# A change to a kernel

A Trainium2 kernel in raw Bass for eight cores. Each change is traced through the code before it is run; then its result is given, and at the end why.

## The inputs

The reference program's inputs, by name, type and shape, before any split over the cores:

~~~text
x: float32 [2, 512, 1024]
ctx_4096: float32 [2, 1024, 1024]
L0_attn_Wq: float32 [1024, 1024]
L0_attn_Wk: float32 [1024, 1024]
L0_attn_Wv: float32 [1024, 1024]
L0_attn_Wo: float32 [1024, 1024]
L0_xattn_x1_scale: float32 [1]
L0_xattn_x1_zp: float32 [1]
L0_xattn_x2_scale: float32 [1]
L0_xattn_x2_zp: float32 [1]
L0_ffn_gate_w: float32 [2752, 1024]
L0_ffn_up_w: float32 [2752, 1024]
L0_ffn_down_w: float32 [1024, 2752]
L0_ffn_gate_a: float32 [16, 1024]
L0_ffn_gate_b: float32 [2752, 16]
L0_ffn_up_a: float32 [16, 1024]
L0_ffn_up_b: float32 [2752, 16]
L0_ffn_down_a: float32 [16, 2752]
L0_ffn_down_b: float32 [1024, 16]
~~~

## The kernel

This version passes the check below. Parts that the changes do not touch are left out, as marked.

~~~python
import numpy as np
import concourse.bass as bass
from concourse import mybir
F32 = mybir.dt.float32
F32R = mybir.dt.float32r
BF16 = mybir.dt.bfloat16
FP16 = mybir.dt.float16
ALU = mybir.AluOpType
ACT = mybir.ActivationFunctionType
AX = mybir.AxisListType
NCORES = 8
P = 128
BATCH, SEQ, D = 2, 512, 1024
NK = D // P
KC = SEQ // P
NH, HD = 32, 32
HG = P // HD
NG = NH // HG
HALF = 512
HH = HALF // HD
# ... lines 21 to 25 left out
SM_SCALE = np.float32(1.0) / np.sqrt(np.float32(HD))
# ... lines 27 to 29 left out
KCH = 4
NB = (FH + HALF - 1) // HALF
LASTW = FH - (NB - 1) * HALF
DW = D + RANK
DCOL = ((0, 346, 346), (346, 348, 348), (694, 346, 330))
# ... lines 35 to 41 stand in the diff
def _ffn_chunks():
    order, gate, up, down = [], {}, {}, {}
    n = NATT
    for b in range(NB):
        if b < NB - 1:
# ... lines 47 to 60 left out
FFN, GATE, UP, DOWN = _ffn_chunks()
NCH = NATT + len(FFN)
# ... lines 63 to 65 left out
LOW = ["G" if c in (0, 1, O0 + 1, O0 + 2, O0 + 3) else "V" for c in range(NCH)]
RAW_CYCLE = ["e4", "b1", "e0", "e1", "e2", "e3", "b2", "b3", "e5", "e6", "e7", "b4", "b0"]
def raw_slot(c):
    return f"b{c % BASE_RAW}" if c < NATT else RAW_CYCLE[(c - NATT) % len(RAW_CYCLE)]
RAW_USERS = {}
for _c in range(NCH):
    RAW_USERS.setdefault(raw_slot(_c), []).append(_c)
# ... lines 73 to 82 stand in the diff
WARM = (70, 20, 65)
def at_slot(i, lag):
    n = (i - lag) // HG
    return n if (i - lag) % HG == 0 and 0 <= n < NG else None
def scored(i):
    first = i - SCORE_LAG
    return (first, first + 1) if first % 2 == 0 and 0 <= first < NH else ()
def loaded_count(c):
# ... lines 91 to 97 stand in the diff
    return used_count(PROJ.index((kind, h, 1)), t)
def wait(eng, sem, count):
    if count > 0:
        eng.wait_ge(sem, count)
class Memory:
    def __init__(self, nc, start):
        self.nc, self.top = nc, start
    def new(self, name, shape, dt):
        size = int(np.prod(shape[1:])) * (2 if dt in (BF16, FP16) else 4)
        at = self.top
        self.top += -(-size // 32) * 32
        return self.nc.alloc_sbuf_tensor_at(name, shape, dt, offset=at), at
    def over(self, at, name, shape, dt):
        return self.nc.alloc_sbuf_tensor_at(name, shape, dt, offset=at)
def build_program(nc):
# ... lines 113 to 124 left out
    mem = Memory(nc, 1152)
    xT_hi, at_region = mem.new("xT_hi", [P, NK, SEQ], F32R)
    xT_lo, _ = mem.new("xT_lo", [P, NK, SEQ], F32R)
    vp = [None, None]
    vp[0], _ = mem.new("vp0", [P, KC, HH, 3 * HD], BF16)
    k_rot, at_keys = mem.new("k_rot", [P, 2, SEQ], F32)
    kT_hi, _ = mem.new("kT_hi", [P, 2, SEQ], F32R)
    kT_lo, _ = mem.new("kT_lo", [P, 2, SEQ], F32R)
    vp[1], at_v1 = mem.new("vp1", [P, KC, HH, 3 * HD], BF16)
    NCR = 3
    c_raw = [mem.over(at_keys + 4 * D * i, f"c_raw{i}", [P, D], F32) for i in range(NCR)]
    assert at_keys + 4 * D * NCR <= at_v1
    ext_raw = [mem.over(at_region + 4 * SLOT * i, f"ext_raw{i}", [P, SLOT], F32) for i in range(EXT_RAW)]
    ext_lo = [mem.over(at_region + 4 * SLOT * i, f"ext_lo{i}", [P, SLOT], F32R) for i in range(EXT_RAW)]
# ... lines 139 to 151 stand in the diff
    db_raw = mem.over(at_q2 + 16 * HALF, "db_raw", [R3, D], F32)
    db_st = mem.over(at_q2 + 16 * HALF + 4 * D, "db_st", [R3, D], F32R)
    qT_hi, at_qT = mem.new("qT_hi", [P, NG, P], F32R)
    qT_lo, at_qT_lo = mem.new("qT_lo", [P, NG, P], F32R)
    x3T_hi = mem.over(at_qT, "x3T_hi", [P, NK, P], F32R)
    x3T_lo = mem.over(at_qT_lo, "x3T_lo", [P, NK, P], F32R)
    NPT = 3
# ... lines 159 to 165 stand in the diff
    t_st = mem.over(at_pT + 12 * NK * R3, "t_st", [R3, P], F32R)
    assert 12 * NK * R3 + 4 * P <= 4 * NPT * KC * P + 4 * NPROB * SEQ
    rope, at_rope = mem.new("rope", [P, 2, 2, HALF], F32)
    gb_raw = [mem.over(at_rope + 8 * HALF * i, f"gb_raw{i}", [R3, 2, HALF], F32) for i in range(2)]
    xres, _ = mem.new("xres", [P, D], F32)
    attn, at_attn = mem.new("attn", [P, D], F32)
    xn = mem.over(at_attn, "xn", [P, D], F32)
    angles = mem.over(at_attn, "angles", [P, 2, KC, HG, HD], F32)
    sil = mem.over(at_attn, "sil", [P, HALF], F32)
    hid = mem.over(at_attn + 4 * HALF, "hid", [P, HALF], F32)
    aT_hi, at_aT = mem.new("aT_hi", [P, NK, P], F32R)
    aT_lo, at_aT_lo = mem.new("aT_lo", [P, NK, P], F32R)
    NHT = HALF // P
    hT_hi = mem.over(at_aT, "hT_hi", [P, 2, NHT, P], F32R)
    hT_lo = mem.over(at_aT_lo, "hT_lo", [P, 2, NHT, P], F32R)
    colsum, _ = mem.new("colsum", [P, D], F32)
    rope_k, at_rope_k = mem.new("rope_k_sb", [P, 2, SEQ], F32)
    code = mem.over(at_rope_k, "code", [P, D], BF16)
    q1T = mem.over(at_rope_k + 2 * D, "q1T", [P, NK, P], BF16)
    tab, _ = mem.new("tab_sb", [P, P + 2 * HD + 2 * KC * HD], F32)
    ident_b, _ = mem.new("ident_b", [P, P], BF16)
    ones, _ = mem.new("ones", [P, P], BF16)
    t2, _ = mem.new("t2", [P, R3], F32)
    t2_st, _ = mem.new("t2_st", [R3, P], F32R)
    scal, _ = mem.new("scal", [P, 13], F32)
    stats, _ = mem.new("stats", [P, KC + 2, 2, 6], F32)
    mv, _ = mem.new("mv", [P, KC + 2, 2], F32)
    var, _ = mem.new("var", [P, KC + 2], F32)
    dev, _ = mem.new("dev", [P, KC + 2], F32)
    rstd, _ = mem.new("rstd", [P, KC + 2], F32)
    newt, _ = mem.new("newt", [P, KC + 2], F32)
    neg_max, _ = mem.new("neg_max", [P, NH], F32)
    sums, _ = mem.new("sums", [P, NH], F32)
    rinv, _ = mem.new("rinv", [P, NH], F32)
    warm, _ = mem.new("warm", [P, 2], F32)
    eps, _ = mem.new("eps", [P, 1], F32)
    shift, _ = mem.new("shift", [P, KC + 2], F32)
    ident = tab[:, 0:P]
# ... lines 204 to 207 left out
    bank = [nc.alloc_psum_tensor(f"bank{i}", [P, HALF], F32) for i in range(8)]
# ... lines 209 to 218 left out
    def width(c):
        if c < NATT:
            return KCH * HALF
        kind, b, _ = FFN[c - NATT]
        return {"g": KCH * HALF, "u": KCH * HALF, "gu": KCH * 2 * LASTW}.get(kind, 2 * DW)
    def chunk_source(c):
        if c < NATT:
            return watt[c]
        kind, b, i = FFN[c - NATT]
        if kind in "gu" and kind != "gu":
# ... lines 229 to 243 left out
    x_turned, x_hi_made, x_lo_made = sem("x_turned"), sem("x_hi_made"), sem("x_lo_made")
    rope_ab, rope_c = sem("rope_ab"), sem("rope_c")
    angles_made, angles_turned, rope_k_made, keys_made, k_swapped, k_sin, k_cos, k_sum, k_hi, k_lo = (sem(n) for n in (
        "angles_made", "angles_turned", "rope_k_made", "keys_made", "k_swapped", "k_sin", "k_cos", "k_sum", "k_hi", "k_lo"))
    rope_turned, rope_hi, rope_lo = sem("rope_turned"), sem("rope_hi"), sem("rope_lo")
    v1_made, v_rest, v2_made, v3_made = (sem(n) for n in ("v1_made", "v_rest", "v2_made", "v3_made"))
    c_scaled, c_clipped, c_coded = sem("c_scaled"), sem("c_clipped"), sem("c_coded")
    score_done, max_made, exp_done = sem("score_done"), sem("max_made"), sem("exp_done")
    p_turned, p_hi_made, p_lo_made, av_done = (sem(n) for n in ("p_turned", "p_hi_made", "p_lo_made", "av_done"))
    rinv_made, o_summed, o_normed = sem("rinv_made"), sem("o_summed"), sem("o_normed")
    a_turned, a_hi_made, a_lo_made = sem("a_turned"), sem("a_hi_made"), sem("a_lo_made")
# ... lines 255 to 267 left out
    S_BANK = [4, 5]
    O_BANK = 7
    Y_BANK = [2, 3]
    C_BANK = [0, 1]
    D_BANK = [5, 6, 7]
    L_BANK = [5, 6, 0]
    H_BANK = 4
# ... lines 275 to 281 stand in the diff
        return 2 * (b % 2) + (b < NB - 1)
    def block_width(b):
        return HALF if b < NB - 1 else LASTW
    block = nc.Block()
    with block:
        @block.sync
        def _(sp):
            def load_chunk(c):
                s = raw_slot(c)
                n = RAW_USERS[s].index(c)
                if n > 0:
                    sp.wait_ge(*chunk_done(RAW_USERS[s][n - 1]))
                elif s[0] == "e":
                    i = int(s[1:])
                    if i <= 3:
                        sp.wait_ge(keys_made, NG)
                    if i in (3, 4):
                        sp.wait_ge(av_done, HH)
                    elif i == 5:
                        sp.wait_ge(score_done, NH)
# ... lines 302 to 309 stand in the diff
                    at = slice(2 * P * (pair % 2), 2 * P * (pair % 2 + 1))
                    for i in range(2):
                        sp.dma_start(raw(c)[:, 8 * P * i:8 * P * (i + 1)].rearrange("p (k c) -> p k c", k=KCH),
                                     watt[K0 + 2 * (pair // 2) + i][:, :, at]).then_inc(raw_loaded[s], 16)
                elif src is not None:
                    sp.dma_start(raw(c)[:, 0:width(c)], src.rearrange("p k c -> p (k c)")).then_inc(raw_loaded[s], 16)
                else:
                    _, b, i = FFN[c - NATT]
                    m = NHT * b + 2 * i
                    sp.dma_start(raw(c)[:, :].rearrange("p (m c) -> p m c", m=2),
                                 wdown[m:m + 2].rearrange("m p c -> p m c")).then_inc(raw_loaded[s], 16)
            def load_context(i):
                wait(sp, c_coded, i - NCR + 1)
                sp.dma_start(c_raw[i % NCR][:, :], ctx_in[i]).then_inc(c_loaded[i % NCR], 16)
            def load_gu_b(b):
                n = block_width(b)
                if b < 2:
                    sp.wait_ge(rope_turned, 2)
                else:
                    sp.wait_ge(gb_lo, b - 1)
                sp.dma_start(gb_raw[b % 2][:, :, 0:n], gu_b[:, :, b * HALF:b * HALF + n]).then_inc(gb_loaded[b % 2], 16)
            for t in range(KC):
                for h in range(2):
                    cols = slice(h * HALF, (h + 1) * HALF)
                    sp.dma_start((xtile[t] if t else xres)[:, cols], x_in[t][:, cols]).then_inc(x_loaded[t][h], 16)
                if t == 1:
                    sp.dma_start(tab[:, :], tab_in).then_inc(tab_loaded, 16)
                    load_chunk(0)
# ... lines 338 to 354 stand in the diff
            after_attention = NATT + RAW_CYCLE.index("e6")
            for c in range(NATT, NCH):
                if c == after_attention:
                    sp.wait_ge(av_done, NH)
                    sp.dma_start(a_raw[:, :, :], gu_a).then_inc(a_loaded, 16)
                if c == NATT + len(RAW_CYCLE):
                    sp.wait_ge(prod_done, 2)
                    sp.dma_start(db_raw[:, :], down_b).then_inc(db_loaded, 16)
                for b in range(2, NB):
                    if c == min(GATE[b] - 8 + len(RAW_CYCLE), NCH - 1):
                        load_gu_b(b)
                load_chunk(c)
            for i, j in enumerate(LAST_BANKS):
                at, _, n = DCOL[j]
                sp.wait_ge(y_done, i + 1)
                sp.dma_start(out[:, at:at + n], xres[:, at:at + n]).then_inc(stored, 16)
            sp.wait_ge(stored, 16 * len(DCOL))
        @block.tensor
        def _(pe):
            def weights_hi(c):
                pe.wait_ge(*high_count(c))
# ... lines 376 to 390 left out
            def project(c, t, parts=(0, 1, 2)):
                kind, h, i = PROJ[c]
                dst = bank[Q_BANK[h] if kind == "q" else t][:, :]
                last = product(c, dst, lambda k: xT_hi[:, KCH * i + k, t * P:(t + 1) * P],
                               lambda k: xT_lo[:, KCH * i + k, t * P:(t + 1) * P], HALF, i == 0, i == 1, parts)
                if 2 in parts:
                    last.then_inc(used, 1)
            def turn_x(t):
                for h in range(2):
                    pe.wait_ge(ln_x[t % 2], 2 * (t // 2) + h + 1)
                    wait(pe, x_lo_made, 2 * (t - 2) + h + 1 if t >= 2 else 0)
                    for k in range(KCH):
                        last = pe.transpose(bank[X_BANK[t % 2][h]][:, k * P:(k + 1) * P],
                                            xtile[t][:, (KCH * h + k) * P:(KCH * h + k + 1) * P], ident)
                    last.then_inc(x_turned, 1)
            def project_keys(g, quarter):
                c = K0 + g // 2
                if quarter == 0:
                    weights_hi(c)
                    if g < 2:
# ... lines 411 to 417 stand in the diff
                n = len(steps) // QUARTERS
                for j in range(n * quarter, n * (quarter + 1)):
                    w, x, k = steps[j]
                    if j == 2 * NK:
                        weights_lo(c)
                    last = pe.matmul(bank[g % 2][:, :], w[:, k, P * (g % 2):P * (g % 2 + 1)], x[:, k, :],
                                     start=(j == 0), stop=(j == len(steps) - 1))
                if quarter == QUARTERS - 1:
                    last.then_inc(keys_made, 1)
            def turn_angles():
                pe.wait_ge(angles_made, 2)
                for i in range(2):
                    for t in range(KC):
                        last = pe.transpose(bank[5 + i][:, t * P:(t + 1) * P],
                                            angles[:, i, t, :, :].rearrange("p j d -> p (j d)"), ident)
                    last.then_inc(angles_turned, 1)
            def turn_rope(h):
                pe.wait_ge(rope_ab, h + 1)
                pe.wait_ge(rope_c, h + 1)
                for g in range(HALF // P):
                    last = pe.transpose(bank[Q_BANK[h]][:, g * P:(g + 1) * P],
                                        rope[:, h, 0, g * P:(g + 1) * P], ident)
                last.then_inc(rope_turned, 1)
            def score(pair):
                g = pair[0] // HG
# ... lines 443 to 448 stand in the diff
                        rows = slice(HD * (i % HG), HD * (i % HG + 1))
                        last = pe.matmul(bank[S_BANK[i % 2]][:, :], q[rows, g, :], k[rows, g % 2, :],
                                         start=(n == 0), stop=(n == 2))
                        if n == 2:
                            last.then_inc(score_done, 1)
            def turn_prob(i):
                pe.wait_ge(exp_done, i + 1)
# ... lines 456 to 462 stand in the diff
                last.then_inc(p_turned, 1)
            def attend(i):
                if i == 0:
                    pe.wait_ge(v3_made, 2 * KC)
# ... lines 467 to 469 left out
                if i % HG == 0:
                    wait(pe, o_summed, i // HG)
                dst = bank[O_BANK][:, 3 * HD * (i % HG):3 * HD * (i % HG + 1)]
                for c in range(KC):
                    high = (pT_hi, 3 * HD)
                    low = (pT_lo, 2 * HD)
                    for part, n in ((high, low) if c == 0 else (low, high)):
                        last = pe.matmul(dst[:, 0:n], part[:, i % NPT, c * P:(c + 1) * P], vp[i // HH][:, c, i % HH, 0:n],
                                         start=(c == 0 and n == 3 * HD), stop=(c == KC - 1 and n == 3 * HD))
# ... lines 479 to 486 stand in the diff
                if g == 0:
                    pe.wait_ge(v_rest, 2 * KC)
                for h in range(2):
                    c, k = O0 + 2 * (g // KCH) + h, g % KCH
                    if k == 0:
                        weights_hi(c)
                        weights_lo(c)
                    hi, lo = weights(c, HALF)
                    for part, (a, w) in enumerate(((aT_hi, hi), (aT_lo, hi), (aT_hi, lo))):
                        last = pe.matmul(bank[Y_BANK[h]][:, :], a[:, g, :], w[:, k, :], start=(g == 0 and part == 0),
                                         stop=(g == NG - 1 and part == 2))
# ... lines 498 to 517 left out
            for pair in ((0, 1), (2, 3)):
                for c in range(2):
                    for t in pair:
                        pe.wait_ge(x_hi_made, 2 * t + PROJ[c][2] + 1)
                        weights_hi(c)
                        project(c, t, (0,))
                        pe.wait_ge(x_lo_made, 2 * t + PROJ[c][2] + 1)
                        project(c, t, (1,))
                for c in range(2):
                    for t in pair:
# ... lines 528 to 560 stand in the diff
                    pe.wait_ge(c_coded, NK)
                    pe.wait_ge(exp_done, NH)
                    column_sums(0, 0)
                if i in OUT_SLOT:
                    output_product(OUT_SLOT.index(i))
# ... lines 566 to 625 left out
            def turn_hidden(b):
                pe.wait_ge(hid_made, b + 1)
                wait(pe, h_lo_made, b)
# ... lines 629 to 633 left out
            def turn_t2():
                pe.wait_ge(t2_made, 1)
                pe.transpose(bank[H_BANK][0:R3, 0:P], t2[:, :], ident).then_inc(t2_turned, 1)
            def lora_term(j):
                at, _, n = DCOL[j]
                pe.matmul(bank[L_BANK[j]][:, 0:n], t2_st[:, :], db_st[:, at:at + n],
                          start=(j == 2), stop=True).then_inc(lora_done, 1)
            def down(b, between=None):
                tiles = -(-block_width(b) // P)
                for first in range(0, tiles, 2):
                    c = DOWN[b] + first // 2
                    pair = range(first, min(first + 2, tiles))
# ... lines 646 to 649 left out
                    for i, (n, m, j) in enumerate(steps):
# ... lines 651 to 661 left out
                        at, cols, _ = DCOL[j]
# ... lines 663 to 685 left out
        def _(act):
            def split_high(c):
                s = raw_slot(c)
                act.wait_ge(raw_loaded[s], loaded_count(c))
                if c >= NW:
                    act.wait_ge(*chunk_done(c - NW))
                nc.scalar.activation(w_hi[:, c % NW, 0:width(c)], raw(c)[:, 0:width(c)], ACT.Copy).then_inc(w_hi_made, 1)
# ... lines 693 to 710 left out
            def x_high(t):
                for h in range(2):
                    act.wait_ge(x_turned, 2 * t + h + 1)
                    nc.scalar.activation(xT_hi[:, KCH * h:KCH * (h + 1), t * P:(t + 1) * P],
                                         bank[X_BANK[t % 2][h]][:, :].rearrange("p (k t) -> p k t", k=KCH),
                                         ACT.Copy).then_inc(x_hi_made, 1)
            def rope_high(h):
                act.wait_ge(rope_turned, h + 1)
                nc.scalar.activation(qT_hi[:, KCH * h:KCH * (h + 1), :],
                                     bank[Q_BANK[h]][:, :].rearrange("p (g t) -> p g t", g=KCH),
                                     ACT.Copy).then_inc(rope_hi, 1)
            def keys_high(g):
                act.wait_ge(k_sum, g + 1)
                wait(act, score_done, HG * (g - 1))
                nc.scalar.activation(kT_hi[:, g % 2, :], bank[g % 2][:, :], ACT.Copy).then_inc(k_hi, 1)
            def value_first(v):
                h, t = v // KC, v % KC
                act.wait_ge(used, project_count("v", h, t))
                nc.scalar.activation(vp[h][:, t, :, 0:HD],
                                     bank[t][:, :].rearrange("p (h d) -> p h d", d=HD), ACT.Copy).then_inc(v1_made, 1)
# ... lines 731 to 734 left out
            def exponent(i):
                act.wait_ge(max_made, i + 1)
                wait(act, p_turned, i - NPROB + 1)
                nc.scalar.activation(prob[:, i % NPROB, :], bank[S_BANK[i % 2]][:, :], ACT.Exp, bias=neg_max[:, i:i + 1],
                                     accum_out=sums[:, i:i + 1]).then_inc(exp_done, 1)
            def prob_high(i):
                act.wait_ge(p_turned, i + 1)
                wait(act, av_done, i - NPT + 1)
                nc.scalar.activation(pT_hi[:, i % NPT, :], bank[p_bank(i)][:, :], ACT.Copy,
                                     scale=P_SCALE).then_inc(p_hi_made, 1)
            def attn_high(g):
                act.wait_ge(a_turned, g + 1)
                nc.scalar.activation(aT_hi[:, g, :], bank[a_bank(g)][:, 0:P], ACT.Copy).then_inc(a_hi_made, 1)
            act.wait_ge(const_made, 1)
            act.wait_ge(eps_made, 1)
            nc.scalar.activation(warm[:, 0:1], warm[:, 1:2], ACT.Sqrt)
            root(1, 0, 2)
            normalise(1)
            x_high(0)
            x_high(1)
            split_high(1)
            root(2, 2, 2)
            normalise(3)
            act.wait_ge(tab_loaded, 16)
            nc.scalar.activation(ident_b[:, :], ident, ACT.Copy)
            x_high(2)
            x_high(3)
# ... lines 762 to 805 stand in the diff
            root(3, KC)
            for j in range(2, 4):
                split_quarter(NATT + 2, j)
            for h in range(2):
                act.wait_ge(col_done, h + 1)
                nc.scalar.activation(colsum[:, h * HALF:(h + 1) * HALF], bank[S_BANK[h]][:, :], ACT.Copy).then_inc(col_made, 1)
            act.wait_ge(code_affine, 1)
            cols = slice(HALF, D)
            nc.scalar.activation(xn[:, cols], bank[Y_BANK[1]][:, :], ACT.Identity, scale=CSC, bias=CBI).then_inc(code_scaled, 1)
            act.wait_ge(code_turned, 1)
            nc.scalar.activation(q1T[:, 0:KCH, :], bank[6][:, :].bitcast(BF16)[:, 0:HALF].rearrange("p (k t) -> p k t", k=KCH),
                                 ACT.Copy).then_inc(q1_out[0], 1)
            act.wait_ge(a_loaded, 16)
            nc.scalar.activation(a_hi[:, :, :], a_raw[:, :, :], ACT.Copy).then_inc(ga_hi, 1)
            split_high(NATT + 3)
            def lora_high(b):
# ... lines 822 to 827 left out
                nc.scalar.activation(gb_st[b % 2][:, :, 0:n], gb_raw[b % 2][:, :, 0:n], ACT.Copy).then_inc(gb_hi, 1)
            root(4, KC + 1)
            nc.scalar.activation(warm[:, 0:1], warm[:, 1:2], ACT.Silu)
            for h in range(2):
                act.wait_ge(x3_turned, h + 1)
                nc.scalar.activation(x3T_hi[:, KCH * h:KCH * (h + 1), :],
                                     bank[4 + h][:, :].rearrange("p (k t) -> p k t", k=KCH), ACT.Copy).then_inc(x3_hi_made, 1)
# ... lines 835 to 837 left out
            nc.scalar.activation(t_st[:, :], bank[6][0:R3, 0:P], ACT.Copy).then_inc(t_hi, 1)
            lora_high(1)
            def silu(b):
                act.wait_ge(used, used_count(GATE[b] + 1))
                wait(act, hid_made, b)
# ... lines 843 to 854 left out
            for c in range(NATT + NW, NCH + NW):
# ... lines 856 to 864 left out
                if c == GATE[2] + NW:
                    act.wait_ge(db_loaded, 16)
                    nc.scalar.activation(db_st[:, :], db_raw[:, :], ACT.Copy).then_inc(db_hi, 1)
# ... lines 868 to 870 left out
            nc.scalar.activation(t2[:, :].rearrange("p (c r) -> p c r", c=3)[:, :, 0:RANK],
                                 bank[D_BANK[2]][:, cols - RANK:cols].unsqueeze(1).broadcast_to([P, 3, RANK]),
                                 ACT.Copy).then_inc(t2_made, 1)
            act.wait_ge(t2_turned, 1)
            nc.scalar.activation(t2_st[:, :], bank[H_BANK][0:R3, 0:P], ACT.Copy).then_inc(t2_hi, 1)
        @block.gpsimd
        def _(pool):
            def split_low(c):
                if LOW[c] == "G":
                    pool.wait_ge(*high_count(c))
                    n = width(c)
                    nc.gpsimd.tensor_tensor(low(c)[:, 0:n], raw(c)[:, 0:n], w_hi[:, c % NW, 0:n].bitcast(F32),
                                            ALU.subtract).then_inc(low_made["G"], 1)
# ... lines 884 to 886 left out
            def keys_sine(g):
                pool.wait_ge(k_swapped, g + 1)
                if g == 0:
                    pool.wait_ge(rope_k_made, 2)
                nc.gpsimd.tensor_tensor(k_rot[:, g % 2, :], k_rot[:, g % 2, :], rope_k[:, 1, :], ALU.mult).then_inc(k_sin, 1)
            def value_third(v):
                h, t = v // KC, v % KC
                pool.wait_ge(v2_made, v + 1)
                nc.gpsimd.tensor_tensor(vp[h][:, t, :, 2 * HD:3 * HD],
                                        rope[:, v % 4 // 2, v % 2, :].rearrange("p (h d) -> p h d", d=HD),
# ... lines 897 to 905 stand in the diff
                if g in (2, 4, 6):
                    pool.wait_ge(o_normed, g - 1)
                    split_low(O0 + g // 2)
        @block.vector
        def _(dve):
# ... lines 911 to 915 left out
            def split_low(c):
                if LOW[c] == "V":
                    dve.wait_ge(*high_count(c))
                    n = width(c)
                    nc.vector.tensor_tensor(low(c)[:, 0:n], raw(c)[:, 0:n], w_hi[:, c % NW, 0:n].bitcast(F32),
                                            ALU.subtract).then_inc(low_made["V"], 1)
            def norm_stats(n, src, h):
                return nc.vector.bn_stats(stats[:, n, h, :], src[:, h * HALF:(h + 1) * HALF])
            def norm_root(k, n, m=1):
                at = slice(n, n + m)
# ... lines 926 to 936 left out
                else:
                    link(nc.vector.tensor_tensor(newt[:, at], rstd[:, at], rstd[:, at], ALU.mult))
                    link(nc.vector.tensor_tensor(newt[:, at], newt[:, at], var[:, at], ALU.mult))
                link(nc.vector.tensor_scalar(newt[:, at], newt[:, at], -0.5, 1.5, ALU.mult, ALU.add))
            def norm_scale(n, m=1):
                return nc.vector.tensor_tensor(rstd[:, n:n + m], rstd[:, n:n + m], newt[:, n:n + m], ALU.mult)
            def normalise(n, dst, src):
                for h in range(2):
                    cols = slice(h * HALF, (h + 1) * HALF)
                    nc.vector.tensor_scalar(dst[:, cols], src[:, cols], mv[:, n, 0:1], rstd[:, n:n + 1],
                                            ALU.subtract, ALU.mult).then_inc(ln_x[0], 1)
            def x_low(t):
                for h in range(2):
                    dve.wait_ge(x_hi_made, 2 * t + h + 1)
                    dst = (slice(None), slice(KCH * h, KCH * (h + 1)), slice(t * P, (t + 1) * P))
                    nc.vector.tensor_tensor(xT_lo[dst], bank[X_BANK[t % 2][h]][:, :].rearrange("p (k t) -> p k t", k=KCH),
# ... lines 953 to 960 stand in the diff
                nc.vector.tensor_tensor(a, src, cos_q.unsqueeze(1).broadcast_to([P, HH, HD]), ALU.mult)
                half = HD // 2
                for to, frm in ((0, half), (half, 0)):
                    last = nc.vector.tensor_tensor(b[:, :, to:to + half], src[:, :, frm:frm + half],
                                                   sin_q[:, to:to + half].unsqueeze(1).broadcast_to([P, HH, half]), ALU.mult)
                last.then_inc(rope_ab, 1)
            def rope_low(h):
                dve.wait_ge(rope_hi, h + 1)
                at = slice(KCH * h, KCH * (h + 1))
                nc.vector.tensor_tensor(qT_lo[:, at, :], bank[Q_BANK[h]][:, :].rearrange("p (g t) -> p g t", g=KCH),
                                        qT_hi[:, at, :].bitcast(F32), ALU.subtract).then_inc(rope_lo, 1)
            def keys_swap(g):
                dve.wait_ge(keys_made, g + 1)
                if g == 0:
                    dve.wait_ge(rope_k_made, 2)
                nc.vector.stream_shuffle(k_rot[:, g % 2, :], bank[g % 2][:, :], swap).then_inc(k_swapped, 1)
                dve.wait_ge(k_swapped, g + 1)
                nc.vector.tensor_tensor(bank[g % 2][:, :], bank[g % 2][:, :], rope_k[:, 0, :], ALU.mult).then_inc(k_cos, 1)
# ... lines 979 to 982 left out
            def keys_low(g):
                dve.wait_ge(k_hi, g + 1)
                nc.vector.tensor_tensor(kT_lo[:, g % 2, :], bank[g % 2][:, :], kT_hi[:, g % 2, :].bitcast(F32),
                                        ALU.subtract).then_inc(k_lo, 1)
            def value_parts(v):
                h, t = v // KC, v % KC
# ... lines 989 to 994 stand in the diff
                nc.vector.tensor_copy(vp[h][:, t, :, HD:2 * HD], rest).then_inc(v2_made, 1)
            def context_codes(i):
                dve.wait_ge(c_scaled, i + 1)
                nc.vector.tensor_scalar(c_raw[i % NCR][:, :], c_raw[i % NCR][:, :], 0.0, QMAX, ALU.max, ALU.min).then_inc(c_clipped, 1)
# ... lines 999 to 1001 left out
            def maximum(i):
                dve.wait_ge(score_done, i + 1)
                nc.vector.tensor_reduce(neg_max[:, i:i + 1], bank[S_BANK[i % 2]][:, :], AX.X, ALU.max,
                                        negate=True).then_inc(max_made, 1)
# ... lines 1006 to 1009 left out
            def attn_sums(g):
                dve.wait_ge(av_done, HG * (g + 1))
                nc.vector.tensor_reduce(attn[:, g * P:(g + 1) * P].rearrange("p (j d) -> p j d", d=HD),
                                        bank[O_BANK][:, 0:3 * P].rearrange("p (j c d) -> p j d c", c=3, d=HD),
                                        AX.X, ALU.add).then_inc(o_summed, 1)
            def attn_norm(g):
                heads = slice(HG * g, HG * (g + 1))
                dve.wait_ge(o_summed, g + 1)
                dve.wait_ge(rinv_made, g + 1)
                dst = attn[:, g * P:(g + 1) * P].rearrange("p (j d) -> p j d", d=HD)
                nc.vector.scalar_tensor_tensor(out=dst, in0=dst, scalar=1.0 / P_SCALE,
                                               in1=rinv[:, heads].unsqueeze(2).broadcast_to([P, HG, HD]),
# ... lines 1022 to 1039 stand in the diff
                    attn_norm(group)
                if at_slot(i, QUARTERS) is not None:
                    keys_sum(at_slot(i, QUARTERS))
            def attn_low(g):
                dve.wait_ge(a_hi_made, g + 1)
                nc.vector.tensor_tensor(aT_lo[:, g, :], bank[a_bank(g)][:, 0:P], aT_hi[:, g, :].bitcast(F32),
                                        ALU.subtract).then_inc(a_lo_made, 1)
            nc.vector.memset(warm[:, :], 1.0)
            nc.vector.memset(ones[:, :], 1.0).then_inc(const_made, 1)
            nc.vector.memset(eps[:, :], EPS).then_inc(eps_made, 1)
            nc.vector.memset(t2[:, :], 0.0)
            def load_stats(t):
                for h in range(2):
                    dve.wait_ge(x_loaded[t][h], 16)
                    last = norm_stats(t, xtile[t] if t else xres, h)
                link(last)
            def tile_scales(t):
# ... lines 1057 to 1059 left out
                normalise(t, xtile[t], xtile[t] if t else xres)
# ... lines 1061 to 1070 left out
            split_low(0)
# ... lines 1072 to 1074 left out
            nc.vector.reciprocal(R1, S1)
            nc.vector.tensor_tensor(S12, S1, S2, ALU.mult)
            nc.vector.tensor_scalar(D1, Z1, -1.0, QMID, ALU.mult, ALU.add)
            link(nc.vector.tensor_scalar(D2, Z2, -1.0, QMID, ALU.mult, ALU.add))
            nc.vector.tensor_tensor(S12D1, S12, D1, ALU.mult)
# ... lines 1080 to 1118 stand in the diff
            for h in range(2):
                dve.wait_ge(used, used_count(O0 + 2 + h))
                ins = nc.vector.bn_stats(stats[:, n2, h, :], bank[Y_BANK[h]][:, :])
            link(ins)
            norm_root(3, n2)
# ... lines 1124 to 1127 left out
            for h in range(2):
                cols = slice(h * HALF, (h + 1) * HALF)
# ... lines 1130 to 1186 left out
            def hidden(b):
                dve.wait_ge(sil_made, b + 1)
                dve.wait_ge(used, used_count(UP[b] + 1))
                wait(dve, h_turned, b)
                n = block_width(b)
                at = 0 if b < NB - 1 else n
                nc.vector.tensor_tensor(hid[:, 0:n], sil[:, 0:n], bank[up_bank(b)][:, at:at + n], ALU.mult).then_inc(hid_made, 1)
# ... lines 1194 to 1219 left out
            at, _, n = DCOL[2]
            nc.vector.tensor_tensor(xres[:, at:at + n], xres[:, at:at + n], bank[D_BANK[2]][:, 0:n], ALU.add).then_inc(y_added, 1)
# ... lines 1222 to 1224 left out
            for i, j in enumerate(LAST_BANKS):
                at, _, n = DCOL[j]
                dve.wait_ge(lora_done, i + 1)
                nc.vector.tensor_tensor(xres[:, at:at + n], xres[:, at:at + n], bank[L_BANK[j]][:, 0:n], ALU.add).then_inc(y_done, 1)
# ... lines 1229 to 1262 left out
    for core in range(NCORES):
# ... lines 1264 to 1267 left out
        maps.append(dict(o, x=np.ascontiguousarray(a["x"][b].reshape(KC, P, D)[order]),
                         ctx=np.ascontiguousarray(a["ctx_4096"][b].reshape(NK, P, D)),
                         tab=np.ascontiguousarray(np.concatenate(tab, 1))))
# ... lines 1271 to 1279 left out
~~~

## The check

Each version is built for the chip and then run in the instruction-level simulator with its race detector on. The run must end, and the outputs must be finite and agree with the reference within bounds. A version can fail by a data race, a semaphore race, a deadlock, NaN or inf, wrong values, a read of memory that it has not written, or a refusal by the build. The simulator fills memory that was never written with NaN and refuses most reads of bytes that still belong to an earlier tile.

## Change 1, to the kernel above

~~~diff
--- before.py
+++ after.py
@@ -35,7 +35,7 @@
 LAST_BANKS = (2, 0, 1)
 TURN_T2, FIRST_LORA = 9, 3
 SLOT = 2 * DW
-PROJ = [(kind, h, i) for kind in "vqk" for h in range(2) for i in range(2)]
+PROJ = [(kind, h, i) for kind, h in (("v", 0), ("q", 0), ("v", 1), ("q", 1), ("k", 0), ("k", 1)) for i in range(2)]
 K0 = 8
 O0 = len(PROJ)
 NATT = O0 + 4
@@ -73,10 +73,10 @@
 def low_count(c):
     return sum(e == LOW[c] for e in LOW[:c + 1])
 QUARTERS = 4
-SCORE_LAG, TURN_LAG, AV_LAG = 6, 8, 9
-SUM_LAG, NORM_LAG = 13, 14
-HIGH_SLOT = ((O0 + 1, 8), (O0 + 2, 16), (O0 + 3, 24), (NATT, 32), (NATT + 1, 37))
-OUT_SLOT = [17, 21, 25, 29, 33, 37, 40, 44]
+SCORE_LAG, TURN_LAG, AV_LAG = 7, 9, 10
+SUM_LAG, NORM_LAG = 14, 16
+HIGH_SLOT = ((O0 + 1, 8), (O0 + 2, 16), (O0 + 3, 24), (NATT, 34), (NATT + 1, 39))
+OUT_SLOT = [18, 22, 26, 30, 34, 38, 42, 46]
 TWO_BANKS = 26
 KEY_SLOTS = QUARTERS * NG
 NSLOT = OUT_SLOT[-1] + 1
@@ -91,7 +91,7 @@
     users = RAW_USERS[raw_slot(c)]
     return sum(32 if K0 <= n < O0 else 16 for n in users[:users.index(c) + 1])
 UNITS = [(0, 0), (0, 1), (1, 0), (1, 1), (0, 2), (0, 3), (1, 2), (1, 3)]
-UNITS += [(c, t) for c in range(2, NCH) if not K0 <= c < O0 for t in range(KC if c < 4 else 1)]
+UNITS += [(c, t) for c in range(2, NCH) if not K0 <= c < O0 for t in range(KC if c in (4, 5) else 1)]
 def used_count(c, t=None):
     return max(i for i, unit in enumerate(UNITS) if unit[0] == c and t in (None, unit[1])) + 1
 def project_count(kind, h, t):
@@ -139,13 +139,11 @@
     assert at_region + 4 * SLOT * 3 <= at_region + 8 * NK * SEQ <= at_region + 4 * SLOT * 4
     assert at_region + 4 * SLOT * 5 <= at_keys and at_region + 4 * SLOT * 6 <= at_v1
     assert at_region + 4 * SLOT * EXT_RAW <= mem.top
-    base_raw, base_lo, at_base = [], [], []
+    base_raw, base_lo = [], []
     for i in range(BASE_RAW):
         one, at = mem.new(f"base_raw{i}", [P, SLOT], F32)
         base_raw.append(one)
         base_lo.append(mem.over(at, f"base_lo{i}", [P, SLOT], F32R))
-        at_base.append(at)
-    xtile = [mem.over(at_base[(4, 4, 3, 3)[t]] + 4 * D * (t % 2), f"xtile{t}", [P, D], F32) for t in range(KC)]
     w_hi, _ = mem.new("w_hi", [P, NW, SLOT], F32R)
     q2, at_q2 = mem.new("q2", [P, NK, D], BF16)
     gb_st = [mem.over(at_q2 + 8 * HALF * i, f"gb_st{i}", [R3, 2, HALF], F32R) for i in range(2)]
@@ -159,7 +157,9 @@
     pT_hi, at_pT = mem.new("pT_hi", [P, NPT, KC * P], FP16)
     pT_lo, _ = mem.new("pT_lo", [P, NPT, KC * P], FP16)
     NPROB = 3
-    prob, _ = mem.new("prob", [P, NPROB, SEQ], F32)
+    prob, at_prob = mem.new("prob", [P, NPROB, SEQ], F32)
+    xtile = [mem.over(at_v1 + 4 * D * t if t < 3 else at_prob, f"xtile{t}", [P, D], F32) for t in range(KC)]
+    assert 4 * D * 3 <= 2 * KC * HH * 3 * HD and 4 * D <= 4 * NPROB * SEQ
     a_raw = mem.over(at_pT, "a_raw", [P, NK, R3], F32)
     a_hi = mem.over(at_pT + 4 * NK * R3, "a_hi", [P, NK, R3], F32R)
     a_lo = mem.over(at_pT + 8 * NK * R3, "a_lo", [P, NK, R3], F32R)
@@ -275,7 +275,7 @@
     def p_bank(i):
         return 0 if i >= TWO_BANKS and i % 2 == TWO_BANKS % 2 else 6
     def a_bank(g):
-        return g % 2 if g < NG - 3 else 1
+        return S_BANK[0] if g < NG - 3 else 1
     def gate_bank(b):
         return 2 * (b % 2)
     def up_bank(b):
@@ -302,8 +302,6 @@
                         sp.wait_ge(av_done, HH)
                     elif i > 5:
                         sp.wait_ge(av_done, NH)
-                elif c in (3, 4):
-                    sp.wait_ge(x_turned, 2 * KC)
                 src = chunk_source(c)
                 if K0 <= c < O0:
                     pair = c - K0
@@ -338,17 +336,17 @@
                     load_chunk(1)
             load_chunk(2)
             sp.dma_start(scal[:, 0:4], quant_in.partition_broadcast(P)).then_inc(quant_loaded, 16)
+            load_chunk(3)
             for i in range(NCR):
                 load_context(i)
-            load_chunk(3)
             load_chunk(4)
             for i in range(NCR, 2 * NCR):
                 load_context(i)
-            load_chunk(5)
-            load_chunk(6)
+            for c in range(5, 9):
+                load_chunk(c)
             for i in range(2 * NCR, NK):
                 load_context(i)
-            for c in range(7, NATT):
+            for c in range(9, NATT):
                 load_chunk(c)
             load_gu_b(0)
             load_gu_b(1)
@@ -411,7 +409,6 @@
                         pe.wait_ge(v_rest, KC + g + 1)
                     else:
                         pe.wait_ge(k_lo, g - 1)
-                    wait(pe, a_lo_made, g - HG + 1)
                 hi, lo = (w.rearrange("p (k c) -> p k c", k=NK)
                           for w in (w_hi[:, c % NW, 0:KCH * HALF], low(c)[:, 0:KCH * HALF]))
                 steps = [(w, x, k) for w, x in ((hi, xT_hi), (hi, xT_lo), (lo, xT_hi)) for k in range(NK)]
@@ -443,6 +440,8 @@
                 if pair[0] % HH == 0:
                     pe.wait_ge(rope_lo, pair[0] // HH + 1)
                 wait(pe, exp_done, pair[0])
+                if at_slot(pair[0], HG + 6) is not None:
+                    pe.wait_ge(a_lo_made, min((pair[0] - HG - 6) // HG + 1, NG - 3))
                 pe.wait_ge(k_lo, g + 1)
                 for n, (q, k) in enumerate(((qT_hi, kT_hi), (qT_hi, kT_lo), (qT_lo, kT_hi))):
                     for i in pair:
@@ -456,7 +455,6 @@
                 wait(pe, p_lo_made, i if i < TWO_BANKS else i - 1)
                 if i == TWO_BANKS:
                     pe.wait_ge(k_lo, NG - 1)
-                    pe.wait_ge(a_lo_made, NG - 3)
                 for c in range(KC):
                     last = pe.transpose(bank[p_bank(i)][:, c * P:(c + 1) * P],
                                         prob[:, i % NPROB, c * P:(c + 1) * P], ident)
@@ -479,8 +477,12 @@
                 last.then_inc(av_done, 1)
             def turn_attn(g):
                 pe.wait_ge(o_normed, g + 1)
-                pe.wait_ge(k_lo, min(g + 3, NG))
-                wait(pe, a_lo_made, g if g > NG - 3 else 0)
+                if g < NG - 3:
+                    pe.wait_ge(exp_done, HG * (g + 2) + 1)
+                elif g == NG - 3:
+                    pe.wait_ge(k_lo, NG)
+                else:
+                    pe.wait_ge(a_lo_made, g)
                 pe.transpose(bank[a_bank(g)][:, 0:P], attn[:, g * P:(g + 1) * P], ident).then_inc(a_turned, 1)
             def output_product(g):
                 pe.wait_ge(a_lo_made, g + 1)
@@ -528,33 +530,33 @@
                         project(c, t, (2,))
                     if pair[0] == 0:
                         turn_x(2 + c)
-            for c in range(2, 4):
-                if c == 3:
+            for c in range(2, K0):
+                weights_hi(c)
+                if PROJ[c][0] == "q":
+                    project(c, 0)
+                    continue
+                for t in range(KC):
+                    if c == 4:
+                        pe.wait_ge(v_rest, t + 1)
+                    project(c, t, (0, 1) if c == 4 else (0, 1, 2))
+                for t in range(KC if c == 4 else 0):
+                    project(c, t, (2,))
+                if c == 4:
+                    turn_rope(0)
                     turn_angles()
-                weights_hi(c)
-                for t in range(KC):
-                    if c == 2:
-                        pe.wait_ge(v_rest, t + 1)
-                    project(c, t, (0, 1) if c == 2 else (0, 1, 2))
-                for t in range(KC if c == 2 else 0):
-                    project(c, t, (2,))
-            for c in range(4, K0):
-                weights_hi(c)
-                project(c, 0)
-            turn_rope(0)
             for i in range(NSLOT):
                 if i < KEY_SLOTS:
                     project_keys(i // QUARTERS, i % QUARTERS)
-                if i == 2:
+                if i == 3:
                     turn_rope(1)
-                if at_slot(i, NORM_LAG) is not None:
-                    turn_attn(at_slot(i, NORM_LAG))
                 if scored(i):
                     score(scored(i))
                 if 0 <= i - TURN_LAG < NH:
                     turn_prob(i - TURN_LAG)
                 if 0 <= i - AV_LAG < NH:
                     attend(i - AV_LAG)
+                if at_slot(i, NORM_LAG) is not None:
+                    turn_attn(at_slot(i, NORM_LAG))
                 if i in (NH + 6, NH + 7):
                     add_residual(i - NH - 6)
                 if i == OUT_SLOT[-2] + 1:
@@ -762,44 +764,45 @@
             nc.scalar.activation(warm[:, 0:1], warm[:, 1:2], ACT.Exp)
             split_high(2)
             split_high(3)
+            for v in range(2):
+                value_first(v)
             act.wait_ge(scal_made, 1)
             for i in range(NCR):
                 context_affine(i)
-            for v in range(KC):
+            for v in range(2, KC):
                 value_first(v)
             split_high(4)
+            split_high(5)
             for i in range(NCR, 2 * NCR):
                 context_affine(i)
-            split_high(5)
             split_high(6)
+            split_high(7)
+            split_high(8)
+            rope_high(0)
+            for i in range(2):
+                act.wait_ge(angles_turned, i + 1)
+                nc.scalar.activation(rope_k[:, i, :], bank[5 + i][:, :], ACT.Copy).then_inc(rope_k_made, 1)
+            split_high(9)
             for v in range(KC, 2 * KC):
                 value_first(v)
             for i in range(2 * NCR, NK):
                 context_affine(i)
-            for i in range(2):
-                act.wait_ge(angles_turned, i + 1)
-                nc.scalar.activation(rope_k[:, i, :], bank[5 + i][:, :], ACT.Copy).then_inc(rope_k_made, 1)
-            split_high(7)
-            split_high(8)
-            split_high(9)
-            split_high(10)
-            rope_high(0)
-            split_high(11)
-            split_high(12)
+            for c in range(10, 13):
+                split_high(c)
             rope_high(1)
             for i in range(NSLOT):
-                if at_slot(i, NORM_LAG) is not None:
-                    attn_high(at_slot(i, NORM_LAG))
                 if 0 <= i - TURN_LAG < NH:
                     prob_high(i - TURN_LAG)
                 for n in scored(i):
                     exponent(n)
                 if at_slot(i, QUARTERS) is not None:
                     keys_high(at_slot(i, QUARTERS))
+                if at_slot(i, NORM_LAG) is not None:
+                    attn_high(at_slot(i, NORM_LAG))
                 for c, first in HIGH_SLOT:
                     if first <= i < first + 4:
                         split_quarter(c, i - first)
-                if i == NH + 8:
+                if i == NH + 9:
                     nc.scalar.activation(warm[:, 0:1], warm[:, 1:2], ACT.Sqrt)
             for j in range(2):
                 split_quarter(NATT + 2, j)
@@ -897,9 +900,9 @@
                                         vp[h][:, t, :, HD:2 * HD], ALU.subtract).then_inc(v3_made, 1)
             for c in range(2):
                 split_low(c)
-            for v in range(2 * KC):
-                value_third(v)
             for h in range(2):
+                for v in range(KC * h, KC * (h + 1)):
+                    value_third(v)
                 rope_sum(h)
             for g in range(NG):
                 keys_sine(g)
@@ -953,8 +956,7 @@
                                             xT_hi[dst].bitcast(F32), ALU.subtract).then_inc(x_lo_made, 1)
             def rope_products(h):
                 dve.wait_ge(used, project_count("q", h, 0))
-                if h == 0:
-                    dve.wait_ge(v3_made, 2 * KC)
+                dve.wait_ge(v3_made, KC * (h + 1))
                 src = bank[Q_BANK[h]][:, :].rearrange("p (h d) -> p h d", d=HD)
                 a = rope[:, h, 0, :].rearrange("p (h d) -> p h d", d=HD)
                 b = rope[:, h, 1, :].rearrange("p (h d) -> p h d", d=HD)
@@ -989,6 +991,8 @@
                 rest = rope[:, v % 4 // 2, v % 2, :].rearrange("p (h d) -> p h d", d=HD)
                 dve.wait_ge(v1_made, v + 1)
                 wait(dve, v3_made, v - 3)
+                if v == KC:
+                    dve.wait_ge(rope_turned, 1)
                 nc.vector.tensor_tensor(rest, bank[t][:, :].rearrange("p (h d) -> p h d", d=HD), vp[h][:, t, :, 0:HD],
                                         ALU.subtract).then_inc(v_rest, 1)
                 dve.wait_ge(v_rest, v + 1)
@@ -1022,18 +1026,18 @@
                                                op0=ALU.mult, op1=ALU.mult).then_inc(o_normed, 1)
             def attention_slot(i):
                 group = at_slot(i, SUM_LAG)
-                if at_slot(i, NORM_LAG) is not None:
-                    attn_low(at_slot(i, NORM_LAG))
+                if at_slot(i, NORM_LAG + 1) is not None:
+                    attn_low(at_slot(i, NORM_LAG + 1))
                 if at_slot(i, QUARTERS) is not None:
                     keys_swap(at_slot(i, QUARTERS))
                 if group is not None:
                     heads = slice(HG * group, HG * (group + 1))
                     nc.vector.reciprocal(rinv[:, heads], sums[:, heads]).then_inc(rinv_made, 1)
                     attn_sums(group)
+                for n in scored(i):
+                    maximum(n)
                 if at_slot(i, QUARTERS + 1) is not None:
                     keys_low(at_slot(i, QUARTERS + 1))
-                for n in scored(i):
-                    maximum(n)
                 if 0 <= i - TURN_LAG < NH:
                     prob_low(i - TURN_LAG)
                 if group is not None:
@@ -1080,39 +1084,40 @@
             link(nc.vector.tensor_tensor(KDD, D1, D2, ALU.mult))
             link(nc.vector.tensor_scalar(KDD, KDD, float(D), None, ALU.mult))
             nc.vector.reciprocal(R2, S2).then_inc(scal_made, 1)
-            for c in range(1, 4):
-                split_low(c)
+            split_low(2)
+            split_low(3)
+            for v in range(2):
+                value_parts(v)
             dve.wait_ge(tab_loaded, 16)
             for i in range(2):
                 nc.vector.tensor_copy(angles[:, i, :, :, :],
                                       cos_sin_k[:, i, :, :].unsqueeze(2).broadcast_to([P, KC, HG, HD])).then_inc(angles_made, 1)
             for i in range(NCR):
                 context_codes(i)
-            for v in range(KC):
+            for v in range(2, KC):
                 value_parts(v)
             split_low(4)
+            rope_products(0)
+            split_low(5)
             for i in range(NCR, 2 * NCR):
                 context_codes(i)
-            split_low(5)
             split_low(6)
+            rope_low(0)
+            for c in range(7, 10):
+                split_low(c)
             for v in range(KC, 2 * KC):
                 value_parts(v)
             for i in range(2 * NCR, NK):
                 context_codes(i)
-            split_low(7)
-            split_low(8)
-            rope_products(0)
-            split_low(9)
-            rope_low(0)
+            split_low(10)
             rope_products(1)
-            split_low(10)
-            rope_low(1)
-            split_low(11)
             for i in range(NSLOT):
                 attention_slot(i)
-                if i == QUARTERS:
-                    split_low(12)
-                if i == NH + 7:
+                if i == 3:
+                    rope_low(1)
+                if i in (5, 6):
+                    split_low(6 + i)
+                if i == NH + 9:
                     split_low(NATT)
             n2, n3 = KC, KC + 1
             split_low(NATT + 1)
~~~

### Trace

1. The hunks, in order.
- `PROJ`: new order v0 (chunks 0,1), q0 (2,3), v1 (4,5), q1 (6,7), k (8-11).
- Lags: score 7, turn 9, av 10, sum 14, norm 16; `HIGH_SLOT`, `OUT_SLOT`; NSLOT becomes 47.
- `UNITS`: four units for chunks 4 and 5, one for 2, 3, 6, 7.
- `xtile`: moves from base_raw to vp1 (tiles 0-2) and `prob` (tile 3); the `x_turned` wait in `load_chunk` goes.
- `a_bank`: bank 4 for g<5, else bank 1; waits changed in `project_keys`, `score`, `turn_prob`, `turn_attn`.
- SP load order; PE, ACT, Pool and DVE orders.
- `rope_products` and `value_parts`: waits on `v3_made` and `rope_turned`.
- `attention_slot`: attn_low one slot later, maximum ahead of keys_low.

2. `used` counts. PE runs c=2, c=3 with t=0 only, then c=4 (four increments from the `(2,)` pass), c=5 (four), then 6 and 7. `UNITS` lists (2,0),(3,0),(4,0..3),(5,0..3),(6,0),(7,0). These match. `project_count("v",1,t)` finds chunk 5 and `project_count("q",0,0)` chunk 3. The K chunks stay 8-11. The host packing of `watt` is among the omitted lines; nothing printed shows a mismatch.

3. `xtile` bytes. vp1 holds 4·16·96·2 = 12288 bytes, exactly three tiles of 4096. `prob` holds 6144, enough for tile 3. Context buffers end at or before `at_v1`. Who first overwrites? `value_first(4)` writes vp1 after `used` for chunk 5, later on PE than every turn_x; `exponent(0)` writes prob later still. Raw slots b3 and b4 no longer hold x, so the dropped `x_turned` wait protected nothing else. Closed.

4. The rope buffer is shared. Do q0's products overwrite value remainders? `rope_products(0)` writes rope[:,0,0:2], which held v=0,1. `dve.wait_ge(v3_made, KC * (h + 1))` gives 4, so Pool has read all four. Then `value_parts(4)` overwrites rope[:,0,0], which turn_rope(0) reads. `dve.wait_ge(rope_turned, 1)` orders that, and turn_rope itself waited on rope_c. v=5 overwrites rope[:,0,1], already consumed by rope_sum(0), which rope_c signals. rope_products(1) waits v3_made 8. Pool's order (thirds 0-3, sum 0, thirds 4-7, sum 1) agrees.

5. Does the startup order cycle? The value of NW is not printed. The slot-8 `split_quarter(13)` needs chunk 13-NW; 5 fits, giving chunk 8, done at PE slot 7. The walk uses 5 for both w_hi and the raw slots.
- SP: contexts 3-5 need c_coded 1-3, produced after value_first(0,1) and the angles; chunk 5 follows. Chunks 7 and 8 need chunks 2 and 3 done. Contexts 6,7 need c_coded 4,5; DVE makes those after split_low(5), whose chunk is already loaded.
- ACT: split_high(8) needs chunk 3. rope_high(0) needs turn_rope(0), which follows c=4 on PE. split_high(9) needs chunk 4. value_first(4) needs chunk 5, whose low part DVE made earlier.
- DVE: rope_low(0) waits for rope_high(0), which waits on split_high(8) and on turn_rope(0); turn_rope(0) needs rope_products(0), issued earlier on DVE. split_low(7) to (9) then wait on ACT only.
- PE c=4 needs v_rest 1..4 and low 4, both issued before rope_low(0).
No cycle. DVE no longer names split_low(1), but `LOW` gives chunks 0 and 1 to Pool.

6. `Q_BANK` is not printed. In the passing code chunk 6 wrote q1 after turn_angles with no printed wait for the ACT reads of banks 5 and 6, which points away from those banks for q, and values fill 0-3; that leaves 4 and 7. X-bank reads are closed by PE's `x_lo_made` waits reaching 8. Score pair 0 needs rope_lo 1, and k_lo 1, which DVE issues in slot 5 after rope_low(1) in slot 3. DVE and ACT queues are strict FIFO (the Trainium skill, PSUM page). Either assignment closes for the score banks. Bank 7's first attend also follows prob work after rope_low(1); its remaining waits are omitted.

7. Second rope turn. PE slots 0-3 do keys(0), then turn_rope(1). ACT needs only chunks 5, 6, 7 for split_high(10..12), then rope_high(1). DVE slots 0-3 contain no wait, as the first keys_swap is slot 4. split_low(11) and (12) come at slots 5 and 6. Keys(4) needs chunk 10 at slot 16. Closed.

8. Bank 4 shared by scores and attention transposes. Take g=0: turn_attn at slot 16 waits `exp_done` 9, so head 8 (bank 4, scored at slot 15) is read by exponent and, before it, maximum. The next score, pair (10,11) at slot 17, has `at_slot(10, 10)` = 0 and waits a_lo_made 1. DVE slot 17 begins with attn_low(0), before maximum, so no cycle. ACT's attn_high(0) comes at the end of slot 16, after keys_high(3); that needs k_sum 4, issued by DVE at the end of slot 16. Middle g=2: slot 24, exp_done 17, pair 18 waits a_lo 3. Last g=4: slot 32, exp_done 25, pair 26 at slot 33 waits 5. Pair 30 asks min(6,5)=5, already met. Score start flags clear the bank bits, but no open group lives there: each pair's group has stopped by then.

9. Bank 1 for g=5..7 and bank 0. g=5 at slot 36 waits k_lo 8 (keys_low(7), slot 33). g=6 and 7 wait a_lo 6 and 7. Head 26's transpose into bank 0 at slot 35 waits k_lo 7, and attention no longer uses bank 0. The removed a_lo waits in project_keys guarded banks 0 and 1; transposes now enter bank 1 only after all keys are made. Closed.

10. keys_low after maximum: slot 4g+5 has maximum for pair 4g-2, whose score needs k_lo g, from an earlier slot. Project_keys(g) at slot 4g needs k_lo g-1, from slot 4g-3. keys_high(g) waits score_done 4(g-1), covering all readers of group g-2. Closed.

11. Late slots. Sum g at 14+4g follows attend(4g+3) at 13+4g; attend(4g+4), slot 14+4g, waits o_summed, and DVE issues attn_sums before that slot's prob_low. Output g at 18+4g follows attn_low at 17+4g; the last is 45, then 46, inside 47. Pool after keys_sine(2), (4), (6) waits o_normed 1, 3, 5 from DVE slots 14, 22, 30, before the next keys_swap at 16, 24, 32. Splits at 34 and 39 need chunk 11 (slot 31) and chunk 12 (slot 30). The Sqrt warm at 41 follows the last Exp at 37. DVE split_low(16) at 41 follows quarters 34-37.

12. New operands are existing kinds: an fp32 transpose into PSUM and DVE/ACT reads of it, so no legality change. The riskiest access is the attention transpose into bank 4; the `exp_done` wait and the added `a_lo_made` wait in `score` enclose it. No fault was found; the omitted host packing and `Q_BANK` leave some doubt. The forecast is a pass.

Verdict before the run: it passes the check (chance of passing: 83 in 100).

### Result

The version passed the check. It also gave the right result on a Trainium2 chip.

## Why change 1 passed

A near version failed with a data race:

~~~text
PsumBankConflict: PSUM bank conflict (core 0): Activation READ(bank7) and the earlier PE WRITE(bank7) both use PSUM bank 7, partitions 0-31, and nothing orders them: the earlier instruction is PE instruction #561 and engine Activation is only synchronized with PE instructions through #543.
Prior Instruction I-970 :  PE Matmult out=[dt.float32@bank7_set+96:[[512, 128], [1, 96]]] in=[dt.bfloat16@vp0_51_set+5088:[[6144, 128], [1, 96]], dt.float16@pT_hi_95_set+1408:[[1536, 128], [1, 128]]] start_tensor_calc=False stop_tensor_calc=True tile_size=(128, 128) tile_position=(0, 0)  update:S[av_done]++1
[cut]
~~~

From that version to this one (the hunks that bear on the fault; 2 others are left out):

~~~diff
--- before.py
+++ after.py
@@ -75,7 +75,7 @@
 QUARTERS = 4
 SCORE_LAG, TURN_LAG, AV_LAG = 7, 9, 10
-SUM_LAG, NORM_LAG = 14, 15
+SUM_LAG, NORM_LAG = 14, 16
 HIGH_SLOT = ((O0 + 1, 8), (O0 + 2, 16), (O0 + 3, 24), (NATT, 34), (NATT + 1, 39))
-OUT_SLOT = [18, 22, 26, 30, 33, 37, 41, 45]
+OUT_SLOT = [18, 22, 26, 30, 34, 38, 42, 46]
 TWO_BANKS = 26
 KEY_SLOTS = QUARTERS * NG
@@ -275,5 +275,6 @@
     def p_bank(i):
         return 0 if i >= TWO_BANKS and i % 2 == TWO_BANKS % 2 else 6
-    a_cols = slice(3 * P, 4 * P)
+    def a_bank(g):
+        return S_BANK[0] if g < NG - 3 else 1
     def gate_bank(b):
         return 2 * (b % 2)
@@ -440,4 +441,6 @@
                     pe.wait_ge(rope_lo, pair[0] // HH + 1)
                 wait(pe, exp_done, pair[0])
+                if at_slot(pair[0], HG + 6) is not None:
+                    pe.wait_ge(a_lo_made, min((pair[0] - HG - 6) // HG + 1, NG - 3))
                 pe.wait_ge(k_lo, g + 1)
                 for n, (q, k) in enumerate(((qT_hi, kT_hi), (qT_hi, kT_lo), (qT_lo, kT_hi))):
@@ -475,6 +478,11 @@
             def turn_attn(g):
                 pe.wait_ge(o_normed, g + 1)
-                wait(pe, a_lo_made, g)
-                pe.transpose(bank[O_BANK][:, a_cols], attn[:, g * P:(g + 1) * P], ident).then_inc(a_turned, 1)
+                if g < NG - 3:
+                    pe.wait_ge(exp_done, HG * (g + 2) + 1)
+                elif g == NG - 3:
+                    pe.wait_ge(k_lo, NG)
+                else:
+                    pe.wait_ge(a_lo_made, g)
+                pe.transpose(bank[a_bank(g)][:, 0:P], attn[:, g * P:(g + 1) * P], ident).then_inc(a_turned, 1)
             def output_product(g):
                 pe.wait_ge(a_lo_made, g + 1)
@@ -542,6 +550,4 @@
                 if i == 3:
                     turn_rope(1)
-                if at_slot(i, NORM_LAG) is not None:
-                    turn_attn(at_slot(i, NORM_LAG))
                 if scored(i):
                     score(scored(i))
@@ -550,4 +556,6 @@
                 if 0 <= i - AV_LAG < NH:
                     attend(i - AV_LAG)
+                if at_slot(i, NORM_LAG) is not None:
+                    turn_attn(at_slot(i, NORM_LAG))
                 if i in (NH + 6, NH + 7):
                     add_residual(i - NH - 6)
@@ -739,5 +747,5 @@
             def attn_high(g):
                 act.wait_ge(a_turned, g + 1)
-                nc.scalar.activation(aT_hi[:, g, :], bank[O_BANK][:, a_cols], ACT.Copy).then_inc(a_hi_made, 1)
+                nc.scalar.activation(aT_hi[:, g, :], bank[a_bank(g)][:, 0:P], ACT.Copy).then_inc(a_hi_made, 1)
             act.wait_ge(const_made, 1)
             act.wait_ge(eps_made, 1)
@@ -1019,6 +1027,6 @@
             def attention_slot(i):
                 group = at_slot(i, SUM_LAG)
-                if at_slot(i, NORM_LAG) is not None:
-                    attn_low(at_slot(i, NORM_LAG))
+                if at_slot(i, NORM_LAG + 1) is not None:
+                    attn_low(at_slot(i, NORM_LAG + 1))
                 if at_slot(i, QUARTERS) is not None:
                     keys_swap(at_slot(i, QUARTERS))
@@ -1039,5 +1047,5 @@
             def attn_low(g):
                 dve.wait_ge(a_hi_made, g + 1)
-                nc.vector.tensor_tensor(aT_lo[:, g, :], bank[O_BANK][:, a_cols], aT_hi[:, g, :].bitcast(F32),
+                nc.vector.tensor_tensor(aT_lo[:, g, :], bank[a_bank(g)][:, 0:P], aT_hi[:, g, :].bitcast(F32),
                                         ALU.subtract).then_inc(a_lo_made, 1)
             nc.vector.memset(warm[:, :], 1.0)
~~~

The riskiest move puts attention transposes into bank 4, which the even heads' scores also use. `pe.wait_ge(exp_done, HG * (g + 2) + 1)` holds a transpose until the even head's scores are read: for group 0, count 9, head 8. The next even score waits too: pair (10, 11) hits `pe.wait_ge(a_lo_made, ...)` with count 1, and `attn_low(0)`, first in DVE slot 17, supplies it. For groups 5 to 7 bank 1 is entered after `k_lo` 8.

The near version put the transpose in bank 7, columns `3 * P` to `4 * P`, beside `attend`'s output. The message's PE write increments `av_done`; offset 5088 in `vp0` (3·1536 + 5·96) and 1408 in `pT_hi` (2·512 + 384) make it head 5. It is issued in slot 15, after that slot's `turn_attn(0)`. The bank 7 read on Activation is `attn_high(0)`: the other reads printed in ACT's slots are of banks 0, 1, 4, 5 and 6. It waits only for `a_turned`, and #543 fits the transpose of `turn_attn(0)`, since six score matmuls, four probability transposes and the eight matmuls of head 5 follow it in slot 15 and make the 18 up to #561; nothing in the printed lines makes head 5's `attend` wait for that read. Disjoint columns do not help: the PSUM page of the Trainium skill says two engines on one bank and quadrant collide, and the detector applies the same rule. `a_bank` takes the transposes out of bank 7. No chip result is given for the near version.

The trace in hindsight. Step 8 decided it: its slots and counts (`exp_done` 9, 17, 25; `a_lo_made` 1, 3, 5) recount correctly. One step has false words: step 7, "DVE slots 0-3 contain no wait"; slot 3 holds `rope_low(1)`, whose `dve.wait_ge(rope_hi, h + 1)` waits for 2. That wait closes, since `rope_high(1)` precedes ACT's slot loop and needs only PE's slot 3. Step 6 rested on inference about the unprinted `Q_BANK`, and steps 5, 7 and 11 on an assumed 5 for the unprinted `NW`, with 5 raw slots. The pass settles the doubts about host packing and bank assignment for this version on the simulator; the stated chip result agrees.

To carry over. When a transpose moves into a PSUM bank that another stream uses, check both directions by bank rather than by column: the last reader before the write, and the reader of the transpose before the other stream's next matmul.
